# A change to a kernel

A Trainium2 kernel in Tile for eight cores. Each change is traced through the code before it is run; then its result is given, and at the end why.

## The inputs

From the reference program:

~~~python
kernel_name = 'mk_early_fusion_d1_tok_img768_r4_a8b857'
~~~

The reference program's inputs, by name, type and shape, before any split over the cores:

~~~text
x: bfloat16 [32, 224, 224, 3]
txt: bfloat16 [32, 77, 192]
L0_tok_W: bfloat16 [3840, 192]
L0_tok_b: bfloat16 [192]
L0_attn_ln_w: bfloat16 [192]
L0_attn_w_comp: bfloat16 [192, 128]
L0_attn_w_qkv: bfloat16 [128, 576]
L0_attn_w_reso: bfloat16 [128, 48]
L0_attn_qn_w: bfloat16 [16]
L0_attn_kn_w: bfloat16 [16]
L0_attn_w_outgate: bfloat16 [128, 192]
L0_attn_head_decay: bfloat16 [12]
L0_attn_temperature: bfloat16 [1]
L0_attn_w_proj: bfloat16 [192, 192]
L0_attn_memn_w: bfloat16 [192]
L0_attn_ffn_ln_w: bfloat16 [192]
L0_attn_w1: bfloat16 [192, 512]
L0_attn_w2: bfloat16 [192, 512]
L0_attn_w3: bfloat16 [512, 192]
L0_ffn_router_w: bfloat16 [8, 192]
L0_ffn_w1: bfloat16 [8, 192, 768]
L0_ffn_b1: bfloat16 [8, 768]
L0_ffn_w2: bfloat16 [8, 768, 192]
L0_ffn_b2: bfloat16 [8, 192]
~~~

## The kernel

This version passes the check below. Parts that the changes do not touch are left out, as marked.

~~~python
from contextlib import ExitStack, nullcontext
import numpy as np
import concourse.bass as bass
import concourse.tile as tile
from concourse import mybir
F32 = mybir.dt.float32
F16 = mybir.dt.float16
BF16 = mybir.dt.bfloat16
I32 = mybir.dt.int32
ALU = mybir.AluOpType
ACT = mybir.ActivationFunctionType
AX = mybir.AxisListType
ENG = mybir.EngineType
CORES = ("core_a", "core_b", "hbm")
BLOCKS = ((0, 1), (2, 3), (4, 5), (6, 7), (8,))
NB = len(BLOCKS)
ATTN_AT, ATTN_LEN = (0, 20, 40, 60, 80), (60, 60, 60, 60, 55)
MOE_AT, MOE_LEN = {0: 60, 1: 86, 4: 150}, {0: 25, 1: 30, 4: 15}
SPARSE = (2, 3)
SPARSE_AT, SPARSE_LEN = 122, 40
T0 = BLOCKS[SPARSE[0]][0]
NS = sum(len(BLOCKS[b]) for b in SPARSE)
NSLOT = (2 * 128 * NS - 8) // 128 + 8
ROW = 256
NCOL = 1152
def input_shard_spec():
    return {
        "x": (CORES, None, None, None),
        "txt": (CORES, None, None),
    }
def _constants():
    p = np.arange(128)
    ident = np.eye(128)
    causal = (p[:, None] <= p[None, :]).astype(np.float64)
    block = causal * ((p[:, None] // 32) == (p[None, :] // 32))
    km = np.zeros((128, 4, 17))
    km[p, p // 32, :] = (p % 32 < 16)[:, None]
    c16 = np.concatenate([ident, causal, block, km.reshape(128, -1)], axis=1).astype(np.float16)
    pos = np.stack([p, 128 + p, 256 + p % 32], 1)
    inv = 1.0 / 10000.0 ** (np.arange(0, 16, 2) / 16.0)
    fr = pos[:, :, None] * inv[None, None, :]
    cos = np.concatenate([np.cos(fr), np.cos(fr)], -1)
    sin = np.concatenate([-np.sin(fr), np.sin(fr)], -1)
# ... lines 44 to 48 left out
def kernel(tc: tile.TileContext, ins: dict, outs: list) -> None:
    nc = tc.nc
    out = outs[0]
    V, A, G, PE = nc.vector, nc.scalar, nc.gpsimd, nc.tensor
    c16_np, c32_np = _constants()
    c16_d = nc.inline_tensor(c16_np, name="c16_tab")
    c32_d = nc.inline_tensor(c32_np, name="c32_tab")
    def bc(ap, axis, n):
        ap = ap.unsqueeze(axis)
        shape = list(ap.shape)
        shape[axis] = n
        return ap.to_broadcast(shape)
    with (
        tc.sbuf_pool(name="const", bufs=1) as cp,
        tc.sbuf_pool(name="big", bufs=1) as bp,
        tc.tile_pool(name="dram", bufs=1, space=bass.MemoryType.DRAM) as dp_,
        tc.psum_pool(name="psa", bufs=2) as pa_pool,
        tc.psum_pool(name="psb", bufs=2) as pb_pool,
        tc.psum_pool(name="psc", bufs=2) as pc_pool,
        tc.psum_pool(name="psw", bufs=2) as pw_pool,
    ):
        def ps(dtype=F32, b=1):
            pool = (pa_pool, pb_pool, pc_pool)[b % 3]
            return pool.tile([128, 512 if dtype == F32 else 1024], dtype, name="ps_t", tag="ps")
        def ps2():
            return pw_pool.tile([128, 512], F32, name="pw_t", tag="pw")
# ... lines 75 to 77 left out
        xs = xp_.tile([56, 2, 14, 384], BF16, name="xs")
        xv = ins["x"].rearrange("i (y t p) (g x) c -> (i y) t p g (x c)", y=14, t=2, g=14)
        xsv = xs[:].rearrange("q t g (p f) -> q t p g f", p=8)
        wraw = xp_.tile([128, 2, 15, 192], BF16, name="wraw")
        wv = ins["L0_tok_W"].rearrange("(t p k) d -> p t k d", t=2, p=128)
        txs = cp.tile([77, 4, 192], BF16, name="txs")
        c16 = cp.tile([128, c16_np.shape[1]], F16, name="c16")
        c32 = cp.tile([128, c32_np.shape[1]], F32, name="c32")
        wcb = cp.tile([96, 2, 128], BF16, name="wcb")
        wall = cp.tile([128, 816], BF16, name="wall")
        wpb = cp.tile([96, 2, 192], BF16, name="wpb")
        wfb = cp.tile([96, 2, 1024], BF16, name="wfb")
        w3b = cp.tile([128, 4, 192], BF16, name="w3b")
        rwb = cp.tile([8, 192], BF16, name="rwb")
        b2b = cp.tile([8, 192], BF16, name="b2b")
        m1a = bp.tile([128, 8, 768], BF16, name="m1a")
        m1b = bp.tile([128, 8, 768], BF16, name="m1b")
        m2 = bp.tile([128, 8, 6, 192], BF16, name="m2")
        nc.sync.dma_start(c16[:], c16_d[:])
        nc.scalar.dma_start(c32[:], c32_d[:])
        for p in range(8):
            (nc.sync, nc.scalar)[p % 2].dma_start(xsv[:, 0, p], xv[:, 0, p])
        nc.scalar.dma_start(wraw[:, 0], wv[:, 0])
        nc.scalar.dma_start(wraw[:, 1], wv[:, 1])
        for p in range(8):
            nc.sync.dma_start(xsv[:, 1, p], xv[:, 1, p])
        nc.sync.dma_start(txs[:], ins["txt"].rearrange("i t d -> t i d"))
        nc.sync.dma_start(wcb[:], ins["L0_attn_w_comp"].rearrange("(m p) n -> p m n", p=96))
        nc.sync.dma_start(wall[:, 0:576], ins["L0_attn_w_qkv"][:])
        nc.sync.dma_start(wall[:, 576:768], ins["L0_attn_w_outgate"][:])
        nc.sync.dma_start(wall[:, 768:816], ins["L0_attn_w_reso"][:])
        nc.sync.dma_start(wpb[:], ins["L0_attn_w_proj"].rearrange("(m p) n -> p m n", p=96))
        nc.sync.dma_start(wfb[:, :, 0:512], ins["L0_attn_w1"].rearrange("(m p) n -> p m n", p=96))
        nc.sync.dma_start(wfb[:, :, 512:1024], ins["L0_attn_w2"].rearrange("(m p) n -> p m n", p=96))
        nc.sync.dma_start(rwb[:], ins["L0_ffn_router_w"][:])
        nc.sync.dma_start(b2b[:], ins["L0_ffn_b2"][:])
        nc.sync.dma_start(w3b[:], ins["L0_attn_w3"].rearrange("(m p) n -> p m n", p=128))
        G.tensor_copy(m1a[0:1, 0, 0:1], xs[0:1, 1, 0, 336:337])
        G.tensor_copy(m1b[0:1, 0, 0:1], xs[0:1, 1, 0, 336:337])
        G.tensor_copy(m2[0:1, 0, 0, 0:1], xs[0:1, 1, 0, 336:337])
        V.memset(m1b[64:128].rearrange("p e f -> p (e f)").bitcast(F32), 0.0)
        nc.sync.dma_start(m1b[64:65], ins["L0_ffn_b1"][:].unsqueeze(0))
        nc.sync.dma_start(m1a[:], ins["L0_ffn_w1"][:, 0:128].rearrange("e p f -> p e f"))
        nc.sync.dma_start(m1b[0:64], ins["L0_ffn_w1"][:, 128:192].rearrange("e p f -> p e f"))
        for e in range(0, 8, 2):
            nc.sync.dma_start(m2[:, e:e + 2], ins["L0_ffn_w2"][e:e + 2].rearrange("e (j p) d -> p e j d", p=128))
        id16 = c16[:, 0:128]
        causal = c16[:, 128:256]
        blockm = c16[:, 256:384]
# ... lines 127 to 131 left out
        def vec2(name, src):
            t = cp.tile([96, 2], BF16, name=name + "_b")
            nc.gpsimd.dma_start(t[:], src.rearrange("(m p) -> p m", p=96), allow_slow_non_contiguous=True)
            f = cp.tile([96, 2], F32, name=name)
            G.tensor_copy(f[:], t[:])
            return f
# ... lines 138 to 141 left out
        def bvec(name, src, n):
            t = cp.tile([128, n], BF16, name=name + "_b")
            nc.gpsimd.dma_start(t[:], src.partition_broadcast(128))
            f = cp.tile([128, n], F32, name=name)
            G.tensor_copy(f[:], t[:])
            return f
# ... lines 148 to 151 left out
        idb = cp.tile([128, 128], BF16, name="idb")
        V.tensor_copy(idb[:], id16)
        dummy = ps(b=2)
        def warm(rhs, n):
            with tc.high_priority(offset=-100000):
                for _ in range(n):
                    PE.matmul(dummy[:, 0:rhs.shape[-1]], lhsT=id16, rhs=rhs, start=True, stop=True)
        warm(c16[:, 0:452], 22)
        def rsqrt(y, x, n):
            xi = x.bitcast(I32)
            t = wk.tile([128, 72], I32, name="rs_t", tag="rs_t")
            y0 = wk.tile([128, 72], I32, name="rs_y", tag="rs_y")
            u = wk.tile([128, 72], F32, name="rs_u", tag="rs_u")
            V.tensor_scalar(t[:, :n], xi, 1, None, ALU.logical_shift_right)
            V.tensor_scalar(y0[:, :n], t[:, :n], -1.0, float(0x5F3759DF), ALU.mult, ALU.add)
            cur = y0[:, :n].bitcast(F32)
            for it in range(2):
                V.scalar_tensor_tensor(u[:, :n], cur, -0.5, x, ALU.mult, ALU.mult)
                V.tensor_tensor(u[:, :n], u[:, :n], cur, ALU.mult)
                nxt = y if it == 1 else cur
                V.scalar_tensor_tensor(nxt, u[:, :n], 1.5, cur, ALU.add, ALU.mult)
                cur = nxt
        w5 = wraw[:].rearrange("p t (k c) d -> p t k c d", k=5)
        fw, wL, wR, wG, cL, cR = (
            xp_.tile([128, 2, 3, 192], F16, name="w_" + n) for n in ("in", "l", "r", "g", "cl", "cr"))
        for t in range(2):
            W0, W1, W2, W3, W4 = (w5[:, t, k] for k in range(5))
            WP, WQ = (W1, W3) if t == 0 else (W2, W4)
            s12, s34, hp_ = (
                xp_.tile([128, 3, 192], F16, name="s%d" % n, tag="s%d" % n, bufs=2) for n in range(3))
            with tc.high_priority(offset=1000):
                G.tensor_tensor(hp_[:], W0, WP, ALU.add)
                G.tensor_tensor(wG[:, t], hp_[:], WQ, ALU.add)
# ... lines 185 to 192 left out
        xT = xp_.tile([128, 6, 14, 56], BF16, name="xT")
        for t in range(2):
            xg = xs[:, t].rearrange("q g (f c) -> q g c f", c=3)
            for c in range(3):
                pt = pw_pool.tile([128, 1024], BF16, name="pt", tag="pw")
# ... lines 198 to 202 left out
        hT = bp.tile([96, 2, NCOL], F16, name="hT")
        V.memset(hT[:, :, 1024:1152], 0.0)
        acc = {}
        for m in range(2):
            for hf in range(2):
                acc[m, hf] = ps(b=m)
        started = set()
        def tmm(m, hf, oap, lhsT, rhs, last=False):
            st = (m, hf) not in started
            started.add((m, hf))
            PE.matmul(oap, lhsT=lhsT, rhs=rhs, start=st, stop=last, skip_group_check=True)
        for ck in range(6):
            t, c = divmod(ck, 3)
            gs = slice(1, 14) if t == 0 else slice(0, 13)
            ge = 0 if t == 0 else 13
            xv4 = xT[:, ck].rearrange("p g (i y) -> p g i y", y=14)
            last = ck == 5
            for m in range(2):
                ms = slice(96 * m, 96 * m + 96)
                a0_, a1_ = (acc[m, hf][0:96, 0:392].rearrange("p (g i y) -> p g i y", g=7, i=4) for hf in range(2))
                tmm(m, 0, a0_[:, 1:7, :, gs], fw[:, t, c, ms], xv4[:, 1:7, :, gs])
                tmm(m, 1, a1_[:, 0:6, :, gs], fw[:, t, c, ms], xv4[:, 7:13, :, gs])
# ... lines 225 to 230 left out
        for m in range(2):
            hv = hT[:, m, 0:1024].rearrange("p (i t) -> p i t", i=4)[:, :, 0:196].rearrange(
                "p i (y g) -> p g i y", y=14)
            for hf in range(2):
                av = acc[m, hf][0:96, 0:392].rearrange("p (g i y) -> p g i y", g=7, i=4)
                ho = hv[:, 7 * hf:7 * hf + 7]
                if m == 0:
                    V.tensor_scalar(ho, av, tokb[:, m:m + 1], None, ALU.add)
                else:
                    A.activation(ho, av, ACT.Identity, bias=tokb[:, m:m + 1])
        tp = ps(BF16)
        tpv = tp[0:96, 0:640].rearrange("p (m i t) -> p m i t", m=2, i=4)
        for m in range(2):
# ... lines 244 to 249 left out
        wk = stack.enter_context(tc.sbuf_pool(name="work", bufs=2, reuse_waits="tile"))
        wqk = cp.tile([128, 384], BF16, name="wqk")
        G.tensor_copy(wqk[:].rearrange("p (s d h) -> p s h d", s=2, d=16),
                      wall[:, 0:384].rearrange("p (s h d) -> p s h d", s=2, h=12))
        wl = cp.tile([96, 2, 128], F16, name="wl")
        for m in range(2):
            V.tensor_scalar(wl[:, m], wcb[:, m], lnw[:, m:m + 1], 0.5, ALU.mult, ALU.mult)
        ones = cp.tile([96, 96], F16, name="ones")
# ... lines 258 to 261 left out
        wcc = cp.tile([96, 2, 128], F16, name="wcc")
        for m in range(2):
            V.scalar_tensor_tensor(wcc[:, m], pm[0:96, 0:128], -1.0 / 192.0, wl[:, m], ALU.mult, ALU.add)
        wp = cp.tile([96, 2, 192], F16, name="wp")
        wf = cp.tile([96, 2, 1024], F16, name="wf")
# ... lines 267 to 272 left out
        rT = cp.tile([128, 2, 8], BF16, name="rT")
        V.tensor_copy(rT[:, 0], rp[:, 0:8])
        V.tensor_copy(rT[0:64, 1], rp[0:64, 8:16])
        ctab = cp.tile([128, 3, 2, 16, 12], F16, name="ctab")
        stab = cp.tile([128, 3, 2, 16, 12], F16, name="stab")
        for j, w in enumerate((qw, kw)):
            cw = cp.tile([128, 3, 16], F16, name="cw%d" % j)
            sw = cp.tile([128, 3, 16], F16, name="sw%d" % j)
# ... lines 281 to 285 left out
        dk = cp.tile([128, 12], F32, name="dk")
# ... lines 287 to 289 left out
        dtt = cp.tile([128, 12], F32, name="dtt")
        V.tensor_scalar(dtt[:], dk[:], -1.0, 1.0, ALU.mult, ALU.add)
        lnd = cp.tile([128, 12], F32, name="lnd")
        A.activation(lnd[:], dk[:], ACT.Ln)
        dtab = cp.tile([128, 3, 24], F32, name="dtab")
        for j in range(3):
            A.activation(dtab[:, j, 0:12], lnd[:], ACT.Exp, scale=posv[:, j:j + 1])
        dtmp = cp.tile([128, 3, 12], F32, name="dtmp")
# ... lines 298 to 300 left out
        dtb = cp.tile([128, 3, 24], BF16, name="dtb")
        V.tensor_copy(dtb[:], dtab[:])
        yTa = bp.tile([128, NCOL], F16, name="yTa")
        yTb = bp.tile([128, NCOL], F16, name="yTb")
        with tc.high_priority(offset=-1000):
            G.memset(yTb[64:128, :], 0.0)
            G.memset(yTb[64:65, :], 1.0)
        kv = bp.tile([128, 4, 2, 3, 68], BF16, name="kv")
        accs = bp.tile([128, 9, 192], F32, name="accs")
        wes = bp.tile([128, 9, 8], F32, name="wes")
        qd = bp.tile([128, 9, 24, 32], BF16, name="qd")
        vg = bp.tile([128, 9, 12, 17], F16, name="vg")
        with tc.high_priority(offset=-1000):
            G.memset(qd[:, :, :, 16:32], 0.0)
            G.memset(vg[:, :, :, 16:17], 1.0)
        res = bp.tile([128, 9, 192], BF16, name="res")
        yr = bp.tile([128, NS, ROW], F16, name="yr")
        ybuf = dp_.tile([NS * 128, ROW], F16, name="ybuf")
        obuf = dp_.tile([NSLOT * 128, 192], F32, name="obuf")
        hot = cp.tile([128, NS, 2, 8], F32, name="hot")
        rank = cp.tile([128, NS, 8], F32, name="rank")
        wk2 = cp.tile([128, NS, 2], F32, name="wk2")
        macc = cp.tile([128, NS + 1, 8], F16, name="macc")
        iti = cp.tile([128, 128], I32, name="iti")
        iota8 = cp.tile([128, 8], F32, name="iota8")
        iota128 = cp.tile([128, 128], F16, name="iota128")
        edge = cp.tile([128, NSLOT + 1], F32, name="edge")
        token = cp.tile([128, NS, 2], F32, name="token")
        slots = cp.tile([1, NSLOT], F32, name="slots")
        ones8 = cp.tile([128, 8], F32, name="ones8")
        ones128 = cp.tile([128, 128], F16, name="ones128")
        with tc.high_priority(offset=-2000):
# ... lines 333 to 339 left out
            iti2 = cp.tile([128, NS, 2], I32, name="iti2")
# ... lines 341 to 345 left out
        mhalf = cp.tile([128, 8], F32, name="mhalf")
        G.memset(mhalf[:], -0.5)
        def attn(b):
            ts = BLOCKS[b]
            TB = len(ts)
# ... lines 351 to 354 left out
            hx = wk.tile([128, TB, 192], F16, name="hx", tag="hx")
# ... lines 356 to 366 left out
            st = wk.tile([128, TB, 2], F32, name="st", tag="st")
            for j in range(TB):
                s6 = wk.tile([128, 6], F32, name="s6", tag="s6", bufs=4)
                V.bn_stats(s6[:], hx[:, j])
                V.bn_aggr(st[:, j], s6[:])
            rx = wk.tile([128, 2, TB], F32, name="rx", tag="rx")
            rs = wk.tile([128, 2, TB], F32, name="rs", tag="rs")
# ... lines 374 to 376 left out
            zh = wk.tile([128, TB, 128], F16, name="zh", tag="zh")
            V.tensor_tensor(zh[:], zp[:, 0:128 * TB].rearrange("p (t d) -> p t d", t=TB), bc(rs[:, 1], 2, 128), ALU.mult)
            tz = wk.tile([128, TB, 128], F16, name="tz", tag="tz")
            A.activation(tz[:], zh[:], ACT.Tanh)
            lat = wk.tile([128, TB, 128], F16, name="lat", tag="lat")
            V.scalar_tensor_tensor(lat[:], tz[:], 1.0, zh[:], ALU.add, ALU.mult)
            xa = wk.tile([128, TB, 192], F16, name="xa", tag="xa", bufs=3)
# ... lines 384 to 390 left out
            latT = wk.tile([128, 128 * TB], F16, name="latT", tag="latT")
            A.copy(latT[:], lp[:, 0:128 * TB])
            qk = wk.tile([128, TB, 2, 16, 12], F16, name="qk", tag="qk", bufs=1)
            ssq = wk.tile([128, TB, 24], F32, name="ssq", tag="ssq")
            tg = wk.tile([128, TB, 240], F16, name="tg", tag="tg")
            sog = wk.tile([128, TB, 192], F16, name="sog", tag="sog", bufs=3)
            vt = wk.tile([128, TB, 192], F16, name="vt", tag="vt")
            for j in range(TB):
# ... lines 399 to 401 left out
                sq = wk.tile([128, 2, 16, 12], F32, name="sq", tag="sq")
# ... lines 403 to 412 left out
            rq = wk.tile([128, TB * 24], F16, name="rq", tag="rq")
# ... lines 414 to 416 left out
            dph = wk.tile([128, TB, 12], F32, name="dph", tag="dph")
            a0 = wk.tile([128, TB, 12], F32, name="a0", tag="a0")
            a1 = wk.tile([128, TB, 12], F32, name="a1", tag="a1")
            gate = wk.tile([128, TB, 12], F32, name="gate", tag="gate")
# ... lines 421 to 424 left out
            qn = wk.tile([128, 2 * TB, 16, 12], F16, name="qn", tag="qn")
            q4 = qk[:].rearrange("p t s d h -> p (t s) d h")
            V.tensor_tensor(qn[:], q4, bc(rq[:].rearrange("p (s h) -> p s h", h=12), 2, 16), ALU.mult)
            t1 = wk.tile([128, 2 * TB, 16, 12], F16, name="t1", tag="t1")
            t2 = wk.tile([128, 2 * TB, 16, 12], F16, name="t2", tag="t2")
# ... lines 430 to 456 left out
            on = wk.tile([128, TB, 192], F16, name="on", tag="on")
            so = wk.tile([128, TB], F32, name="so", tag="so")
            yield
            for j, i in enumerate(ts):
                tq, tk = ps(BF16, b), ps(BF16, b)
                for c in range(3):
                    PE.transpose(tq[:, 128 * c:128 * c + 128], qd[:, i, 4 * c:4 * c + 4].rearrange("p h d -> p (h d)"),
# ... lines 464 to 466 left out
                qT = wk.tile([128, 3, 128], BF16, name="qT", tag="qT")
                kT = wk.tile([128, 3, 128], BF16, name="kT", tag="kT")
                A.copy(qT[:].rearrange("p c t -> p (c t)"), tq[:, 0:384])
                V.tensor_copy(kT[:].rearrange("p c t -> p (c t)"), tk[:, 0:384])
                S = wk.tile([128, 4, 3, 128], BF16, name="S", tag="S")
                mk = blockm if i == 8 else causal
                for r in range(4):
                    sp = ps(b=b)
                    rows = slice(32 * r, 32 * r + 32)
                    for c in range(3):
# ... lines 477 to 479 left out
                    if r % 2 == 0 or i == 8:
                        V.tensor_tensor(S[:, r], sv, bc(mk, 1, 3), ALU.mult)
                    else:
                        A.copy(S[:, r], sv)
                        G.affine_select(S[:, r], S[:, r], pattern=[[0, 3], [1, 128]], compare_op=ALU.is_ge, fill=0.0,
                                        base=0, channel_multiplier=-1)
                yield
                op = ps(b=b)
                first = True
                if i == 8:
                    for im in range(4):
                        po = slice(32 * im, 32 * im + 32)
                        for c in range(3):
                            PE.matmul(op[po, 68 * c:68 * c + 68], lhsT=qT[:, c, po], rhs=kv[:, im, 1, c],
                                      start=c == 0, stop=False, skip_group_check=True)
                    first = False
# ... lines 496 to 504 left out
                if i < 8:
                    im, half = divmod(i, 2)
                    kp = ps(b=b)
                    srcs = [i] if half == 0 else [i - 1, i]
                    for n, s in enumerate(srcs):
                        for c in range(3):
                            PE.matmul(kp[:, 68 * c:68 * c + 68],
                                      lhsT=qd[:, s, 12 + 4 * c:16 + 4 * c].rearrange("p h d -> p (h d)"),
                                      rhs=vg[:, s, 4 * c:4 * c + 4].rearrange("p h d -> p (h d)"),
                                      start=n == 0 and c == 0, stop=n == len(srcs) - 1, skip_group_check=True)
                    V.tensor_tensor(kv[:, im, half], kp[:, 0:204].rearrange("p (c n) -> p c n", c=3),
                                    bc(kvm, 1, 3), ALU.mult)
                o3 = op[:, 0:204].rearrange("p (h e) -> p h e", e=17)
                den = wk.tile([128, 12], F32, name="den", tag="den")
                V.tensor_scalar(den[:], o3[:, :, 16], 1e-5, None, ALU.max)
                V.reciprocal(den[:], den[:])
                V.tensor_tensor(on[:, j].rearrange("p (h e) -> p h e", e=16), o3[:, :, 0:16], bc(den[:], 2, 16), ALU.mult)
                junk = wk.tile([128, 192], F16, name="junk", tag="junk")
                A.activation(junk[:], on[:, j], ACT.Square, scale=float(192.0 ** -0.5), accum_out=so[:, j:j + 1])
                yield
            ro = wk.tile([128, TB], F32, name="ro", tag="ro")
            G.tensor_scalar(so[:], so[:], 1e-6, None, ALU.add)
            G.tensor_tensor(ro[:], so[:], mhalf[:, 0:TB], ALU.pow)
            ot = ps(F16, b)
            for j in range(TB):
                for m in range(2):
                    PE.transpose(ot[0:96, 128 * (TB * m + j):128 * (TB * m + j) + 128], on[:, j, 96 * m:96 * m + 96], id16)
            oT = wk.tile([96, 2, 128 * TB], F16, name="oT", tag="oT")
            A.copy(oT[:].rearrange("p m t -> p (m t)"), ot[0:96, 0:256 * TB])
            x1 = wk.tile([128, TB, 192], F32, name="x1", tag="x1", bufs=1)
            so2 = wk.tile([128, TB], F32, name="so2", tag="so2")
            for j, i in enumerate(ts):
                ap_ = ps(b=b)
                for m in range(2):
                    PE.matmul(ap_[:, 0:192], lhsT=oT[:, m, 128 * j:128 * j + 128], rhs=wp[:, m], start=m == 0, stop=m == 1)
                at = wk.tile([128, 192], F32, name="at", tag="at")
                V.scalar_tensor_tensor(at[:], ap_[:, 0:192], ro[:, j:j + 1], sog[:, j], ALU.mult, ALU.mult)
                V.tensor_tensor(x1[:, j], at[:], xa[:, j], ALU.add)
                G.tensor_tensor(accs[:, i], at[:], accs[:, i], ALU.add)
                junk2 = wk.tile([128, 192], F16, name="junk2", tag="junk")
                A.activation(junk2[:], x1[:, j], ACT.Square, scale=float(192.0 ** -0.5), accum_out=so2[:, j:j + 1])
            yield
            ro2 = wk.tile([128, TB], F32, name="ro2", tag="ro2")
            G.tensor_scalar(so2[:], so2[:], 1e-6, None, ALU.add)
            G.tensor_tensor(ro2[:], so2[:], mhalf[:, 0:TB], ALU.pow)
            xn = wk.tile([128, TB, 192], F16, name="xn", tag="xn")
            for j in range(TB):
                V.tensor_scalar(xn[:, j], x1[:, j], ro2[:, j:j + 1], None, ALU.mult)
            xt = ps(F16, b)
            for j in range(TB):
                for m in range(2):
                    PE.transpose(xt[0:96, 128 * (TB * m + j):128 * (TB * m + j) + 128], xn[:, j, 96 * m:96 * m + 96], id16)
            xnT = wk.tile([96, 2, 128 * TB], F16, name="xnT", tag="xnT")
            A.copy(xnT[:].rearrange("p m t -> p (m t)"), xt[0:96, 0:256 * TB])
            yield
            nt = 128 * TB
            gT = wk.tile([128, 4, nt], F16, name="gT", tag="gT", bufs=1)
            for fc in range(4):
                pa, pb = ps(b=b), ps(b=b)
                for m in range(2):
                    PE.matmul(pa[:, 0:nt], lhsT=wf[:, m, 128 * fc:128 * fc + 128], rhs=xnT[:, m],
# ... lines 566 to 569 left out
                sa = wk.tile([128, nt], F16, name="sa", tag="sa")
                A.activation(sa[:], pa[:, 0:nt], ACT.Tanh, scale=0.5)
                V.scalar_tensor_tensor(sa[:], sa[:], 1.0, pa[:, 0:nt], ALU.add, ALU.mult)
                V.tensor_tensor(gT[:, fc], pb[:, 0:nt], sa[:], ALU.mult)
                yield
            mv = wk.tile([128, TB, 2], F32, name="mv", tag="mv")
            for j, i in enumerate(ts):
                fp = ps(b=b)
                for fc in range(4):
                    PE.matmul(fp[:, 0:192], lhsT=gT[:, fc, 128 * j:128 * j + 128], rhs=w3b[:, fc],
                              start=fc == 0, stop=fc == 3)
                V.scalar_tensor_tensor(accs[:, i], fp[:, 0:192], 0.5, accs[:, i], ALU.mult, ALU.add)
                s6 = wk.tile([128, 6], F32, name="s6b", tag="s6", bufs=4)
                V.bn_stats(s6[:], accs[:, i])
                V.bn_aggr(mv[:, j], s6[:])
            yield
            rv = wk.tile([128, TB], F32, name="rv", tag="rv")
            G.tensor_scalar(rv[:], mv[:, :, 1], 1e-5, None, ALU.add)
            G.tensor_tensor(rv[:], rv[:], mhalf[:, 0:TB], ALU.pow)
            sparse = b in SPARSE
            if sparse:
                js = slice(i0 - T0, i0 - T0 + TB)
                y = yr[:, js]
            else:
                y = wk.tile([128, TB, 192], F16, name="y", tag="y")
            for j, i in enumerate(ts):
                V.tensor_scalar(y[:, j, 0:192], accs[:, i], mv[:, j, 0:1], rv[:, j:j + 1], ALU.subtract, ALU.mult)
            if sparse:
                nc.sync.dma_start(ybuf[:].rearrange("(j p) c -> p j c", p=128)[:, js], yr[:, js])
            bs = slice(bcol, bcol + nt)
            yp = ps(F16, b)
            for j in range(TB):
                PE.transpose(yp[:, 128 * j:128 * j + 128], y[:, j, 0:128], id16)
                PE.transpose(yp[0:64, nt + 128 * j:nt + 128 * j + 128], y[:, j, 128:192], id16)
            V.tensor_copy(yTa[:, bs], yp[:, 0:nt])
            A.copy(yTb[0:64, bs], yp[0:64, nt:2 * nt])
            yield
            lg = ps(b=b)
            for j in range(TB):
                cs = slice(bcol + 128 * j, bcol + 128 * j + 128)
# ... lines 610 to 613 left out
            ls = wk.tile([128, TB, 8], F32, name="ls", tag="ls")
            mx = wk.tile([128, TB, 8], F32, name="mx", tag="mx")
# ... lines 616 to 619 left out
            if not sparse:
                nb = wk.tile([128, TB], F32, name="nb", tag="nb")
                tw = wk.tile([128, TB, 8], F32, name="tw", tag="tw")
# ... lines 623 to 625 left out
                ge = wk.tile([128, TB, 8], F32, name="ge", tag="ge")
# ... lines 627 to 629 left out
            else:
                ix = wk.tile([128, TB, 8], mybir.dt.uint32, name="ix", tag="ix")
                for j in range(TB):
                    V.max_index(ix[:, j], mx[:, j], ls[:, j])
                ixf = wk.tile([128, TB, 2], F32, name="ixf", tag="ixf")
# ... lines 635 to 637 left out
                both = wk.tile([128, TB, 8], F16, name="both", tag="both")
                V.tensor_tensor(both[:], hot[:, js, 0], hot[:, js, 1], ALU.add)
                rk = ps(b=b)
                for j in range(TB):
                    n = i0 - T0 + j
                    V.tensor_tensor(macc[:, n + 1], macc[:, n], both[:, j], ALU.add)
                    PE.matmul(rk[:, 8 * j:8 * j + 8], lhsT=causal, rhs=both[:, j], start=True, stop=False,
# ... lines 645 to 648 left out
                dm = wk.tile([128, TB, 1], F32, name="dm", tag="dm")
                V.tensor_tensor(dm[:], mx[:, :, 0:1], mx[:, :, 1:2], ALU.subtract)
                A.activation(dm[:], dm[:], ACT.Tanh, scale=0.5)
                for k in range(2):
                    G.tensor_scalar(wk2[:, js, k:k + 1], dm[:], 0.5 - k, 0.5, ALU.mult, ALU.add)
                w2_ = wk.tile([128, TB, 8], F32, name="w2_", tag="w2_")
                G.tensor_tensor(w2_[:], hot[:, js, 1], bc(wk2[:, js, 1], 2, 8), ALU.mult)
                G.tensor_tensor(w8, hot[:, js, 0], bc(wk2[:, js, 0], 2, 8), ALU.mult)
                G.tensor_tensor(w8, w8, w2_[:], ALU.add)
            w16 = wk.tile([128, TB, 8], F16, name="w16", tag="w16")
            V.tensor_copy(w16[:], w8)
            wt = ps(F16, b)
            for j in range(TB):
                PE.transpose(wt[0:8, 128 * j:128 * j + 128], w16[:, j], id16)
            wT = wk.tile([8, nt], F16, name="wT", tag="wT")
            A.copy(wT[:], wt[0:8, 0:nt])
            for j, i in enumerate(ts):
                bpm = ps(b=b)
                PE.matmul(bpm[:, 0:192], lhsT=wT[:, 128 * j:128 * j + 128], rhs=b2b[:], start=True, stop=True)
                bw = wk.tile([128, 192], F32, name="bw", tag="at")
                A.copy(bw[:], bpm[:, 0:192])
                G.tensor_tensor(accs[:, i], bw[:], accs[:, i], ALU.add)
            yield
        def moe(b):
            ts = BLOCKS[b]
            nt = 128 * len(ts)
            bs = slice(128 * ts[0], 128 * ts[0] + nt)
            hh = {}
            def up(e, k):
                if k == 0:
                    hh[e] = wk.tile([128, 6, nt], BF16, name="hh", tag="hh")
                w = ps2()
                for s in range(2):
                    fs = slice(256 * k + 128 * s, 256 * k + 128 * s + 128)
                    wo = w[:, nt * s:nt * s + nt]
                    PE.matmul(wo, lhsT=m1a[:, e, fs], rhs=yTa[:, bs], start=True, stop=False, skip_group_check=True)
                    PE.matmul(wo, lhsT=m1b[:, e, fs], rhs=yTb[:, bs], start=False, stop=True, skip_group_check=True)
                A.activation(hh[e][:, 2 * k:2 * k + 2].rearrange("p s t -> p (s t)"), w[:, 0:2 * nt], ACT.Gelu)
            def down(e, j):
                i = ts[j]
                dp = ps2()
                for f in range(6):
                    PE.matmul(dp[:, 0:192], lhsT=hh[e][:, f, 128 * j:128 * j + 128], rhs=m2[:, e, f],
                              start=f == 0, stop=f == 5)
                dst = accs[:, i] if e < 7 else res[:, i]
                V.scalar_tensor_tensor(dst, dp[:, 0:192], wes[:, i, e:e + 1], accs[:, i], ALU.mult, ALU.add)
            for k in range(3):
                up(0, k)
                yield
            for e in range(8):
                for k in range(3):
                    if e < 7:
                        up(e + 1, k)
                    if k < len(ts):
                        down(e, k)
                    yield
        def experts():
            cn = ps(b=0)
            PE.matmul(cn[:, 0:8], lhsT=ones128[:], rhs=macc[:, NS], start=True, stop=True)
            full = wk.tile([128, 8, NS], F32, name="full", tag="full", bufs=1)
            V.tensor_tensor(full[:], bc(cn[:, 0:8], 2, NS), bc(edge[:, 0:NS], 1, 8), ALU.is_gt)
            nt_ = wk.tile([128, 3, 8], F32, name="nt_", tag="nt_", bufs=1)
            V.tensor_reduce(nt_[:, 0], full[:], AX.X, ALU.add)
# ... lines 712 to 714 left out
            at_ = wk.tile([128, NS, 8], F32, name="at_", tag="at_", bufs=1)
            V.tensor_tensor(at_[:], rank[:], bc(nt_[:, 2], 1, NS), ALU.add)
            pick = wk.tile([128, NS, 2, 8], F32, name="pick", tag="pick", bufs=1)
            V.tensor_tensor(pick[:], hot[:], bc(at_[:], 2, 2), ALU.mult)
            row = wk.tile([128, NS * 2], F32, name="row", tag="row", bufs=1)
            V.tensor_reduce(row[:], pick[:].rearrange("p t k e -> p (t k) e"), AX.X, ALU.add)
            ge_ = wk.tile([128, 2 * NS, NSLOT + 1], F32, name="ge_", tag="ge_", bufs=1)
            V.tensor_tensor(ge_[:], bc(row[:], 2, NSLOT + 1), bc(edge[:], 1, 2 * NS), ALU.is_ge)
            hi = wk.tile([128, 2 * NS], F32, name="hi", tag="hi", bufs=1)
            V.tensor_reduce(hi[:], ge_[:, :, 1:NSLOT + 1], AX.X, ALU.add)
            lo = wk.tile([128, 2 * NS], F32, name="lo", tag="lo", bufs=1)
            V.scalar_tensor_tensor(lo[:], hi[:], -128.0, row[:], ALU.mult, ALU.add)
            G.tensor_tensor(ge_[:, :, 0:NSLOT], ge_[:, :, 0:NSLOT], ge_[:, :, 1:NSLOT + 1], ALU.subtract)
            tb = wk.tile([128, 2 * NS, NSLOT], F16, name="tb", tag="tb", bufs=1)
            G.tensor_tensor(tb[:], ge_[:, :, 0:NSLOT], bc(token[:].rearrange("p t k -> p (t k)"), 2, NSLOT), ALU.mult)
            tab = ps(b=0)
            for n in range(2 * NS):
                oh = wk.tile([128, 128], F16, name="oh", tag="oh", bufs=4)
                V.tensor_scalar(oh[:], iota128[:], lo[:, n:n + 1], None, ALU.is_equal)
                PE.matmul(tab[:, 0:NSLOT], lhsT=oh[:], rhs=tb[:, n], start=n == 0, stop=n == 2 * NS - 1)
            who = wk.tile([128, NSLOT], mybir.dt.uint32, name="who", tag="who", bufs=1)
            V.tensor_copy(who[:], tab[:, 0:NSLOT])
            past = wk.tile([1, NSLOT, 8], F32, name="past", tag="past", bufs=1)
            V.tensor_tensor(past[:], bc(slots[:], 2, 8), bc(nt_[0:1, 1], 1, NSLOT), ALU.is_ge)
            ex_ = wk.tile([1, NSLOT], F32, name="ex_", tag="ex_", bufs=1)
            V.tensor_reduce(ex_[:], past[:], AX.X, ALU.add)
            wi = wk.tile([1, NSLOT], I32, name="wi", tag="wi", bufs=1)
            V.tensor_scalar(wi[:], ex_[:], 7.0, None, ALU.min)
            rowi = wk.tile([128, NS * 2], mybir.dt.uint32, name="rowi", tag="rowi", bufs=1)
            V.tensor_copy(rowi[:], row[:])
            st_ = {}
            def load(s):
                yg = wk.tile([128, ROW], F16, name="yg", tag="yg", bufs=5)
                G.indirect_dma_start(yg[:], None, ybuf[:], bass.IndirectOffsetOnAxis(who[:, s:s + 1], 0))
                st_[s] = [yg]
            def up(s, hf):
                if hf == 0:
                    yg = st_[s][0]
                    tp_ = ps(F16, 0)
                    for m in range(2):
                        PE.transpose(tp_[:, 128 * m:128 * m + 128], yg[:, 128 * m:128 * m + 128], id16)
                    yt = wk.tile([128, 2, 128], F16, name="yt", tag="yt")
                    V.tensor_copy(yt[:].rearrange("p m t -> p (m t)"), tp_[:, 0:256])
                    h_ = wk.tile([128, 6, 128], BF16, name="hs", tag="hs")
                    e = nc.tensor.value_load(wi[0:1, s:s + 1], min_val=0, max_val=7)
                    st_[s] += [yt, h_, e]
                yg, yt, h_, e = st_[s]
                w = ps2()
                for c in range(3):
                    fs = slice(384 * hf + 128 * c, 384 * hf + 128 * c + 128)
                    wo = w[:, 128 * c:128 * c + 128]
                    for m, mt in enumerate((m1a, m1b)):
                        PE.matmul(wo, lhsT=mt[:, bass.ds(e, 1), fs].rearrange("p o f -> p (o f)"), rhs=yt[:, m],
                                  start=m == 0, stop=m == 1, skip_group_check=True)
                A.activation(h_[:, 3 * hf:3 * hf + 3].rearrange("p s t -> p (s t)"), w[:, 0:384], ACT.Gelu)
            def down(s):
                yg, yt, h_, e = st_.pop(s)
                dp = ps(b=2)
                for f in range(6):
                    PE.matmul(dp[:, 0:192], lhsT=h_[:, f],
                              rhs=m2[:, bass.ds(e, 1), f].rearrange("p o d -> p (o d)"), start=f == 0, stop=f == 5)
                og = wk.tile([128, 192], F32, name="og", tag="og", bufs=3)
                V.tensor_copy(og[:], dp[:, 0:192])
                nc.sync.dma_start(obuf[128 * s:128 * s + 128], og[:])
            for s in range(3):
                load(s)
            yield
            for s in range(NSLOT + 1):
                if s + 3 < NSLOT:
                    load(s + 3)
                for hf in range(2):
                    if s < NSLOT:
                        up(s, hf)
                    if hf == 0 and s > 0:
                        down(s - 1)
                    yield
            ob = wk.tile([128, NS, 2, 192], F32, name="ob", tag="ob", bufs=1)
            for j in range(NS):
                for k in range(2):
                    G.indirect_dma_start(ob[:, j, k], None, obuf[:],
                                         bass.IndirectOffsetOnAxis(rowi[:, 2 * j + k:2 * j + k + 1], 0))
            for j in range(NS):
                i = T0 + j
                V.scalar_tensor_tensor(ob[:, j, 0], ob[:, j, 0], wk2[:, j, 0:1], accs[:, i], ALU.mult, ALU.add)
                V.scalar_tensor_tensor(res[:, i], ob[:, j, 1], wk2[:, j, 1:2], ob[:, j, 0], ALU.mult, ALU.add)
            yield
        groups = [list(range(8))]
        ov = out.rearrange("(r i) t d -> t r i d", i=4)
        def finish(b):
            ts = BLOCKS[b]
            n = len(ts)
            ev = wk.tile([128, 8, n * 192], BF16, name="ev", tag="ev", bufs=1)
            with tc.collective(replica_groups=groups, shared_outs=[ev[:]], sems=1) as cc:
                (recv,) = cc.sems
                inc = cc.remote_dma_broadcast_einops(
                    ev[:], res[:, ts[0]:ts[0] + n].rearrange("p t d -> p (t d)"), remote_sem=recv,
                    repeat="R p f -> S p R f")
                cc.wait_inc(recv, inc, acquire=[ev[:]])
            for j, i in enumerate(ts):
                if i < 8:
                    im, half = divmod(i, 2)
                    nc.sync.dma_start(ov[128 * half:128 * half + 128, :, im], ev[:, :, 192 * j:192 * j + 192])
                else:
                    for im in range(4):
                        (nc.sync, nc.scalar)[im % 2].dma_start(ov[256:273, :, im], ev[32 * im:32 * im + 17, :, 192 * j:192 * j + 192])
        plan = []
        for b in range(NB):
            plan.append((ATTN_AT[b], 0, (), attn(b), ATTN_LEN[b] / 22.0, -b))
            if b not in SPARSE:
                plan.append((MOE_AT[b], 1, (b,), moe(b), MOE_LEN[b] / 27.0, 1))
        plan.append((SPARSE_AT, 1, SPARSE, experts(), SPARSE_LEN / (2.0 * NSLOT + 4), 1))
        while plan:
            plan.sort(key=lambda q: q[:3])
            t, kind, done, gen, dt, pr = plan.pop(0)
            with tc.high_priority(offset=2000) if pr == 0 else nullcontext():
                step = next(gen, "end")
            if step == "end":
                for b in done:
                    finish(b)
                continue
            plan.append((t + dt, kind, done, gen, dt, pr))
        stack.close()
~~~

## The check

Each version is built for the chip and then run in the instruction-level simulator with its race detector on. The run must end, and the outputs must be finite and agree with the reference within bounds. A version can fail by a data race, a semaphore race, a deadlock, NaN or inf, wrong values, a read of memory that it has not written, or a refusal by the build. The simulator fills memory that was never written with NaN and refuses most reads of bytes that still belong to an earlier tile. Tile gives a tile its slot at its first write; tiles of one tag take their slots in the order in which the code first writes them, while other ready work may be reordered; a deadlock over slots is found when the kernel is built.

## Change 1, to the kernel above

~~~diff
--- before.py
+++ after.py
@@ -14,10 +14,10 @@
 CORES = ("core_a", "core_b", "hbm")
 BLOCKS = ((0, 1), (2, 3), (4, 5), (6, 7), (8,))
 NB = len(BLOCKS)
-ATTN_AT, ATTN_LEN = (0, 20, 40, 60, 80), (60, 60, 60, 60, 55)
-MOE_AT, MOE_LEN = {0: 60, 1: 86, 4: 150}, {0: 25, 1: 30, 4: 15}
+ATTN_AT, ATTN_LEN = (0, 12, 26, 40, 54), (60, 60, 60, 60, 55)
+MOE_AT, MOE_LEN = {0: 62, 1: 90, 4: 160}, {0: 25, 1: 25, 4: 15}
 SPARSE = (2, 3)
-SPARSE_AT, SPARSE_LEN = 122, 40
+SPARSE_AT, SPARSE_LEN = 118, 40
 T0 = BLOCKS[SPARSE[0]][0]
 NS = sum(len(BLOCKS[b]) for b in SPARSE)
 NSLOT = (2 * 128 * NS - 8) // 128 + 8
~~~

### Trace

1. Diff, in order. `ATTN_AT` becomes (0, 12, 26, 40, 54); attention step sizes stay 60/22 = 2.727 for b=0..3 and 55/22 = 2.5 for b=4. `MOE_AT` becomes 62, 90, 160, with `MOE_LEN` for block 1 cut from 30 to 25. `SPARSE_AT` becomes 118. No tile, shape or operand changes. The order in which generators emit code changes, and with it the order of first writes for shared tags such as `sa` and `at` in `wk`, and for `ps`.

2. Number of segments. `moe` has 3 + 24 = 27 yields and its step is LEN/27. With NS=4, NSLOT = 1016//128 + 8 = 15, and `experts` has 1 + 32 + 1 = 34 yields, matching `2.0 * NSLOT + 4`. Both divisors equal the yield counts, so `/ 22.0` suggests 22 yields in a two-tile `attn`. Fourteen are printed: 1 before the tile loop, 4 in it, 1 after `x1`, 1 after `xnT`, 4 for `fc`, then `mv`, `yTa` and the last. Eight would be in omitted lines. The one-tile block prints 12, hence 20 if the hidden ones are not per tile. This is an inference.

3. Does a consumer now precede its producer in code? Block 0 ends about 60 and `moe(0)` starts at 62. Block 1 ends about 72, `moe(1)` at 90. Blocks 2 and 3 end about 86 and 100, `experts` at 118. Block 4 ends by 109, `moe(4)` at 160. Mixture spans are 62–87, 90–115, 118–158, 160 on; `hh` is not shared by two at once. `finish` still follows each end. Nothing reads early.

4. Do the long-lived tiles run out? `sog` and `xa` have `bufs=3`. Block 0 last reads them in the `x1` segment, index 13, at 35.5; block 3, the fourth user, starts at 40. Block 1 reads at 47.5; block 4 starts at 54. These tags close on the printed `bufs=3`.

5. `x1`, `bufs=1`: written at index 13, last read at 14 by `xn`. Block 3: 75.5 and 78.2; block 4 writes at index 11, 81.5. Ordered without overlap.

6. `gT`, `bufs=1`: first written in the `fc=0` segment (index 15), last read in the `mv` segment (index 19), a span of 10.9. Blocks 0 and 1 are 12 apart: 51.8 against 52.9, separate. Blocks 1–2 and 2–3 are 14 apart, also separate. Block 4 against block 3 differs, because block 4 has fewer segments and a smaller step.

7. Block 3 from 40: `fc` 0..3 at 80.9, 83.6, 86.36, 89.09; `mv` at 91.8. Block 4 from 54, indices 13..16: `fc` 0..3 at 86.5, 89.0, 91.5, 94.0. Emission by step 2's count: b3 fc2, b4 fc0, b4 fc1, b3 fc3, b4 fc2, b3 mv. Under the old times, by step 2's count, block 3 would reach `mv` at 111.8 and block 4 would reach fc0 at 112.5, so there would be no overlap.

8. Can those waits be satisfied? Tag `sa` has the pool's two slots, and first writes follow emission order. `A.activation(sa[:], pa[:, 0:nt], ACT.Tanh, scale=0.5)` for b4 fc0 needs no `gT`, so it takes a slot. Its last reader, `V.tensor_tensor(gT[:, fc], pb[:, 0:nt], sa[:], ALU.mult)`, needs block 4's `gT`, whose single slot block 3 holds. b4 fc1's `sa` takes the second slot likewise; its `pa` can use the PSUM slot freed by fc0's `pa`. b3 fc3's `sa` must come after both and finds no slot. Block 3's `gT` is released only after its `mv` matmul with fc=3, which needs that `sa`. The cycle is b4 `gT` → b3 `gT` release → b3 `sa` → b4 `sa` release → b4 `gT`.

9. Margin: 89.0 against 89.09 is thin. If some hidden yields are per tile, block 4 runs earlier by 2.5 per missing yield, which puts more of its `sa` tiles ahead. With markedly fewer hidden yields common to both blocks (seven: 86.5 against 86.36), b3 fc3 precedes b4 fc1 and one slot remains free, so the cycle would vanish. The deciding yields lie in omitted lines.

10. PSUM pools: block 3 uses `psa`, block 4 `psb`, so the pools neither break nor create this cycle. No new operand or unordered access arises, since Tile orders the conflicting accesses it traces on these tiles.

11. Forecast: the only fault met is the slot cycle between `gT` and `sa` for blocks 3 and 4, certain on every schedule if the count of 22 holds, and found when the kernel is built. The main doubt is the hidden yield count.

Verdict before the run: it deadlocks (chance of passing: 27 in 100).

### Result

The version deadlocked.

~~~text
concourse.bass_interp.DeadlockException: Deadlock detected!
Tile gT_2454 (needed by I-2464, InstTensorTensor from kernel.py::573) is waiting for a slot of tag 'gT' (without tag= or offset=, a tile's tag is its name) of pool 'work' (bufs=1); all of that tag's slots are held by gT_2321.
Tile sa_2546 (needed by I-2547, InstActivation from kernel.py::571) is waiting for a slot of tag 'sa' (without tag= or offset=, a tile's tag is its name) of pool 'work' (bufs=2); all of that tag's slots are held by sa_2461, sa_2516.
Tile ps_t_2565 (needed by I-2567, InstMatmult from kernel.py::565) is waiting for a slot of tag 'ps' of pool 'psb' (bufs=2); all of that tag's slots are held by ps_t_2456, ps_t_2511.
Tile ps_t_2596 (needed by I-2597, InstMatmult from kernel.py::579) is waiting for a slot of tag 'ps' of pool 'psa' (bufs=2); all of that tag's slots are held by ps_t_2540, ps_t_2541.
If the tiles on a line above must be live at the same time, raise bufs= for their tag or give some of them another tag.
Core 0, ins I-2548, InstTensorScalarPtr from kernel.py::572 deadlocked waiting for instruction I-2547, InstActivation from kernel.py::571 to complete in instruction I-2548
Core 0, ins I-2549, InstTensorTensor from kernel.py::573 deadlocked waiting for instruction I-2548, InstTensorScalarPtr from kernel.py::572 to complete in instruction I-2549
Core 0, ins I-2568, InstMatmult from kernel.py::565 deadlocked waiting for instruction I-2567, InstMatmult from kernel.py::565 to start in instruction I-2568
Core 0, ins I-2569, InstMatmult from kernel.py::568 deadlocked waiting for instruction I-2567, InstMatmult from kernel.py::565 to start in instruction I-2569
Core 0, ins I-2570, InstMatmult from kernel.py::568 deadlocked waiting for instruction I-2567, InstMatmult from kernel.py::565 to start in instruction I-2570
Core 0, ins I-2570, InstMatmult from kernel.py::568 deadlocked waiting for instruction I-2569, InstMatmult from kernel.py::568 to start in instruction I-2570
[cut]
~~~

## Trying a fix

Steps 6 to 8 found it: `gT_2454` (block 4) waits on block 3's `gT_2321`, while block 4's `sa_2461` and `sa_2516` keep block 3's `sa_2546` out. The two `ps` lines follow from it. A second `gT` slot cures it and keeps the new times.

~~~diff
--- before.py
+++ after.py
@@ -559,5 +559,5 @@
             yield
             nt = 128 * TB
-            gT = wk.tile([128, 4, nt], F16, name="gT", tag="gT", bufs=1)
+            gT = wk.tile([128, 4, nt], F16, name="gT", tag="gT", bufs=2)
             for fc in range(4):
                 pa, pb = ps(b=b), ps(b=b)
~~~

Block 4 can write its own `gT` while block 3 holds the other slot, so each `sa` reaches its last reader and is released; no third block overlaps there. The extra slot costs 4 * 256 * 2 = 2048 bytes per partition, which likely fits, though left-out tiles hide the exact total. The other risk is a second slot cycle among left-out lines, or a later one hidden by this stop. Chance of passing: 80 in 100.

The patched version passed the check.

The run confirms that a second `gT` slot removes the cycle and that the space suffices; the patched version was not run on a chip. It cures the fault, keeps all the new start times, and gives up 2048 bytes per partition. A third `sa` slot would, by the emission order of step 7, also let block 3 finish, with less memory, but no run tested it. The forecast's "likely fits" rested partly on left-out tiles.

## Why change 1 failed

The deciding rule comes from the text of the check: a slot comes at the first write, and tiles of one tag are first written in code order. Block 3's last `sa` therefore cannot pass block 4's earlier ones, however long they wait.

Before the change, by step 2's inferred count, block 3's last `sa`, at 60 + 49.1 = 109.1, came before block 4's first, at 112.5, so the single `gT` slot was safe.

On a chip. The build stops while the instructions are being ordered, so no program exists and nothing reaches a chip.

The trace in hindsight. Steps 7 and 8 decided it. Step 9's "markedly fewer" is too strong: its own example of seven hidden yields is only one fewer than eight. Step 2's 22 yields, and so the attention times in steps 3 to 9, rested on left-out lines. The message's ids settle step 9's doubt about the order, though they do not prove the count of 22. Step 10's view that the PSUM pools do not create the cycle fits the patched version's pass, which left those pools as they were. The trace named no second fault, and the run showed none.

To carry over. When start times or step lengths of interleaved generators change, list the emission order of segments and check each `bufs=1` tile held across several yields against the tags that its holder must still acquire: a later block that takes all of such a tag's slots, for tiles whose last readers need that `bufs=1` tile's slot, closes a cycle.
